# A change to a kernel

A Trainium2 kernel in raw Bass. Each change is traced through the code before it is run; then its result is given, and at the end why.

## The inputs

From the reference program:

~~~python
kernel_name = 'mk_conv_seq_d2_conv_nchw192_914bc8'
~~~

The reference program's inputs, by name, type and shape:

~~~text
x: float32 [8, 192, 64, 64]
L0_conv_ln_w: float32 [192]
L0_conv_ln_b: float32 [192]
L0_conv_in_proj_w: float32 [384, 192]
L0_conv_conv_w: float32 [192, 1, 3, 3]
L0_conv_conv_b: float32 [192]
L0_conv_x_proj_w: float32 [4, 20, 192]
L0_conv_dt_proj_w: float32 [4, 192, 12]
L0_conv_dt_proj_b: float32 [4, 192]
L0_conv_A_log: float32 [4, 192, 4]
L0_conv_Ds: float32 [4, 192]
L0_conv_out_norm_w: float32 [192]
L0_conv_out_norm_b: float32 [192]
L0_conv_out_proj_w: float32 [192, 192]
L1_conv_g_w: float32 [96, 192]
L1_conv_g_b: float32 [96]
L1_conv_theta_w: float32 [96, 192]
L1_conv_theta_b: float32 [96]
L1_conv_phi_w: float32 [96, 192]
L1_conv_phi_b: float32 [96]
L1_conv_W_w: float32 [192, 96]
L1_conv_W_b: float32 [192]
~~~

## The kernel

This version passes the check below. Parts that the changes do not touch are left out, as marked.

~~~python
from contextlib import ExitStack
import numpy as np
import concourse.bass as bass
from concourse import mybir
F32 = mybir.dt.float32
F32R = mybir.dt.float32r
ALU = mybir.AluOpType
ACT = mybir.ActivationFunctionType
AX = mybir.AxisListType
B, C, HH, WW = 8, 192, 64, 64
L = HH * WW
P = 128
R = C - P
NS, RANK, K = 4, 12, 4
O = 96
T = 512
NCH = L // T
RPC = T // WW
NX = RANK + 2 * NS
NT = NS + NS // 2
NP = NT // 2
LO = 32
PW = WW + 2
G = K * NCH
MT = L // P
MP = MT // 2
NU = 4 * NCH
ALOG_MAX = 85.0
V_LNW, V_LNB, V_CB, V_DS, V_ONW, V_ONB, V_WB = 0, 2, 4, 6, 14, 16, 18
V_A, V_TAP, V_TB, V_PB, NV = 20, 44, 62, 63, 64
def build(nc, nb, x, vec, w_in, w_x, w_dt, sel, fold, ident, w_out, w_att, gb, w_w, out):
# ... lines 32 to 34 left out
    with ctx:
        def sb(name, shape, dt=F32, where=ctx):
            return where.enter_context(nc.sbuf_tensor(name, shape, dt))
        def sem(name):
            return ctx.enter_context(nc.semaphore(name))
        pad0 = sb("pad0", [P, PW * PW])
        pad1 = sb("pad1", [P, PW * PW])
        gate = sb("gate", [P, 2, L])
# ... lines 43 to 70 left out
        ones = sb("ones", [P, P])
        padi = [pad0[:, :].rearrange("p (h w) -> p h w", w=PW), pad1[:, :].rearrange("p (h w) -> p h w", w=PW)]
        Y = [pad0, pad1]
        def chunk(t, c, order, lo=0, hi=P):
            if order == 0:
                return t[lo:hi, bass.ds(c * T, T)].rearrange("p (a b) -> p a b", b=WW)
            return t[lo:hi, 0:L].rearrange("p (h w) -> p w h", w=WW)[:, bass.ds(c * RPC, RPC), :]
        def flat(ap):
            return ap.rearrange("p (a b) -> p a b", b=WW)
# ... lines 80 to 89 left out
        db = sb("db", [R, T], where=lnx)
        sqa = sb("sqa", [P, T], where=lnx)
        sqb = sb("sqb", [R, T], where=lnx)
        lnv = sb("lnv", [P, T], where=lnx)
        rstd = sb("rstd", [P, T], where=lnx)
# ... lines 95 to 97 left out
        ob = sb("ob", [R, T], where=lnx)
        yt = sb("yt", [R, 2, T], where=lnx)
        phf = sb("phf", [O, T], where=lnx)
        zs = sb("zs", [P, 2, T], where=lnx)
# ... lines 102 to 127 left out
        ps = ctx.enter_context(nc.psum_tensor("ps", [P, 8, T], F32))
        rows = [nc.dram_tensor(f"rows{i}", [NS, T], F32, kind="Internal").ap() for i in range(2)]
# ... lines 130 to 133 left out
        def barrier(eng, b, n):
            eng.sem_inc(mark, 1)
            eng.drain().then_inc(stage_done, 1)
            eng.wait_ge(stage_done, b * (5 * stages) + (5 * (n + 1) + 5))
            eng.sem_inc(mark, 1)
        S = {n: sem(n) for n in (
            "consts_set", "dsum_set", "borders_set", "scan_set", "att_set", "thc_set", "mx_link",
            "x_loaded0", "x_loaded1", "x_free", "mean_ready", "dev_ready", "sq_ready", "var_ready", "rstd_ready",
            "scaled", "norm_ready", "z_ready", "xc_ready", "zs_ready", "gate_ready", "tap_ready",
            "conv_link", "conv_ready", "cs_ready", "u_ready",
            "xdbl_ready", "xd_ready", "xhi_ready", "xlo_ready", "dtpre_ready", "soft_ready", "res_ready", "sp_ready",
            "dt_ready", "du_ready", "dA_ready", "rows_saved", "b_loaded0", "b_loaded1", "cbc_ready", "dbu_ready", "scan_link",
            "hc_ready", "summed", "y0_added", "y1_added", "zero_h",
            "yt_ready", "mix_link", "gated_ready", "mixed", "x1_ready", "phi_ready", "phf_ready", "phh_ready", "phl_ready",
            "gt_ready", "gth_ready", "gtl_ready",
            "theta_ready", "thf_ready", "thh_ready", "thl_ready", "top_ready", "top_read", "nmx_ready", "shift_ready",
# ... lines 150 to 152 left out
        LOADS = [(vecs[:, :], vec), (win0[:, :], w_in[0:P]), (win1[:, :], w_in[P:C]), (wx0[:, :], w_x[0:P]), (wx1[:, :], w_x[P:2 * P]),
                 (wdt[:, :], w_dt), (foldw[:, :], fold), (eye[:, :], ident), (wo0[:, :], w_out[0:P]), (wo1[:, :], w_out[P:C]),
                 (wa0[:, :], w_att[0:P]), (wa1[:, :], w_att[P:C]), (gbr[:, :], gb), (ww[:, :], w_w), (gate[0:64, 0, 0:12 * P], sel)]
        NL = 16 * len(LOADS)
        def run_chunks(eng, b, body):
            def place(k, n):
                k, n = k + n // NCH, n % NCH
                return (k, n if k < 2 else NCH - 1 - n) if 0 <= k < K else None
            for k in range(K):
                for n in range(NCH):
                    body(k, n % 2, b * G + (k * NCH + n), place(k, n - 1), place(k, n), place(k, n + 1), place(k, n + 2))
        def run_project(eng, step):
            step(-1, 1, "n")
            step(0, 0, "np")
            step(1, 1, "np")
            step(2, 0, "npc")
            with eng.Fori(0, (NCH - 4) // 2) as cc:
                for e in range(2):
                    step(cc * 2 + (3 + e), (3 + e) % 2, "npcu")
            step(NCH - 1, 1, "pcu")
            step(NCH, 0, "cu")
            step(NCH + 1, 1, "cu")
            step(NCH + 2, 0, "u")
        def run_mix(eng, step):
            step(-1, 1, "n")
            step(0, 0, "np")
            with eng.Fori(0, (NCH - 4) // 2) as cc:
                for e in range(2):
                    step(cc * 2 + (1 + e), (1 + e) % 2, "np")
            step(NCH - 3, 1, "np")
            step(NCH - 2, 0, "np")
            step(NCH - 1, 1, "p")
        def run_attend(eng, attend):
            attend(0, 0, False, True)
            with eng.Fori(0, (NCH - 2) // 2) as cc:
                for e in range(2):
                    attend(cc * 2 + (1 + e), (1 + e) % 2, True, True)
            attend(NCH - 1, 1, True, False)
        TOPS = [0] + [2] * 7 + [3] * 6 + [0] * 2
        FIRST_TOP = [sum(TOPS[:m]) for m in range(MP)]
        assert sum(TOPS) == NU
        LAG = 2
        DEN_AT, RB_AT, WY_AT, WR_AT = 3, 4, 7, 9
        @block.sync
        def _(sp):
            for dst, src in LOADS:
                sp.dma_start(dst, src).then_inc(s_load, 16)
            sp.wait_ge(s_load, NL)
            barrier(sp, 0, -1)
            with sp.Fori(0, nb) as b:
                def loads(n):
                    with sp.Fori(0, NCH // 2) as cc:
                        for q in range(2):
                            i = (b * 2 + n) * NCH + cc * 2 + q
                            sp.wait_ge(S["x_free"], i + 1)
                            sl = bass.ds((cc * 2 + q) * T, T)
                            sp.dma_start(xa[:, q, :], xr[b, 0:P, sl]).then_inc(S[f"x_loaded{q}"], 16)
                            sp.dma_start(xb[:, q, :], xr[b, P:C, sl]).then_inc(S[f"x_loaded{q}"], 16)
                loads(0)
                barrier(sp, b, 0)
                def body(k, par, g, before, now, nxt, after):
                    sp.wait_ge(S["xd_ready"], g + 1)
                    sp.wait_ge(S["dbu_ready"], g * NP + 1)
                    sp.dma_start(rows[par], xd[RANK:RANK + NS, :]).then_inc(S["rows_saved"], 16)
                    sp.wait_ge(S["rows_saved"], g * 16 + 32)
                    whole = rows[par].rearrange("n t -> (n t)").unsqueeze(0).to_broadcast([P, NS * T])
                    sp.dma_start(bs[par][:, 0:2, :, :].rearrange("p q e t -> p (q e t)"), whole).then_inc(S[f"b_loaded{par}"], 16)
                    for half in range(2):
                        part = rows[par].rearrange("(e w) t -> w e t", w=2)[half:half + 1].to_broadcast([R, 2, T])
                        sp.dma_start(bs[par][half * R:half * R + R, 2, :, :], part).then_inc(S[f"b_loaded{par}"], 16)
                run_chunks(sp, b, body)
                barrier(sp, b, 1)
                loads(1)
                barrier(sp, b, 2)
                with sp.Fori(0, NCH) as c:
                    sp.wait_ge(S["fin_ready"], (b * NCH + c) * 2 + 4)
                    sl = bass.ds(c * T, T)
                    sp.dma_start(outr[b, 0:P, sl], fa[:, 0, :]).then_inc(S["out_stored"], 16)
                    sp.dma_start(outr[b, P:C, sl], fa[0:R, 1, :]).then_inc(S["out_stored"], 16)
                sp.wait_ge(S["out_stored"], b * (32 * NCH) + (32 * NCH + 32))
                barrier(sp, b, 3)
        @block.tensor
        def _(pe):
            mm = pe.matmul
            barrier(pe, 0, -1)
            def keep_clock(bank, n):
                for _ in range(n if bank else 0):
                    mm(ps[:, bank, :], selr[:, 0:P], selr[:, 0:T], start=True, stop=True)
            def mean_of(bank, a, r, s, spare):
                mm(ps[:, bank, :], avg[:, :], a, start=True, stop=False)
                keep_clock(spare, 1)
                mm(ps[:, bank, :], avg[0:R, :], r, start=False, stop=True).then_inc(S[s], 1)
                keep_clock(spare, 1)
            with pe.Fori(0, nb) as b:
                def two(bank, part):
                    w0 = slice(part * P, part * P + P)
                    mm(ps[:, bank, :], win0[:, w0], na[:, :], start=True, stop=False)
                    keep_clock(7, 1)
                    m = mm(ps[:, bank, :], win1[:, w0], nb_[:, :], start=False, stop=True)
                    return m
                def step(c, par, which):
                    i, j = b * NCH + c, b * NCH + (c + 1)
                    n = (b * 2) * NCH + (c + 1)
                    q = 1 - par
                    if "n" in which:
                        pe.wait_ge(S[f"x_loaded{q}"], (b * 2) * (16 * NCH) + (c + 1 - q) * 16 + 32)
                        mean_of(0, xa[:, q, :], xb[:, q, :], "mean_ready", 6)
                    if "p" in which:
                        pe.wait_ge(S["norm_ready"], i * 2 + 4)
                        pe.wait_ge(S["gate_ready"], i + 1)
                        two(4, 2)
                        keep_clock(6, 1)
                        two(5, 3).then_inc(S["z_ready"], 1)
                        keep_clock(6, 1)
                    if "n" in which:
                        pe.wait_ge(S["sq_ready"], n * 2 + 2)
                        mean_of(1, sqa[:, :], sqb[:, :], "var_ready", 6)
                    if "p" in which:
                        pe.wait_ge(S["tap_ready"], i * 2 + 2)
                        two(2, 0)
                        keep_clock(6, 1)
                        two(3, 1).then_inc(S["xc_ready"], 1)
                        keep_clock(6, 1)
                run_project(pe, step)
                barrier(pe, b, 0)
                def xdbl(k, c, g):
                    pe.wait_ge(S["xlo_ready"], g + 1)
                    order = k % 2
                    mm(flat(ps[0:64, 0, :]), wx0[:, k * 64:k * 64 + 64], chunk(u[:, 0], c, order), start=True, stop=False,
                       skip_group_check=True)
                    mm(flat(ps[0:64, 0, :]), wx1[:, k * 64:k * 64 + 64], chunk(u[:, 1], c, order), start=False,
                       stop=True, skip_group_check=True).then_inc(S["xdbl_ready"], 1)
                def dtproj(k, g):
                    pe.wait_ge(S["xd_ready"], g + 1)
                    pe.wait_ge(S["dt_ready"], g + 1)
                    for r in range(2):
                        m = mm(ps[:, 6 + r, :], wdt[:, (2 * k + r) * P:(2 * k + r + 1) * P], xd[:, :],
                               start=True, stop=True)
                    m.then_inc(S["dtpre_ready"], 1)
                def spread(q, par):
                    for e in range(2):
                        j = 2 * q + e
                        m = mm(ps[:, 4 + e, :], selr[:, j * P:(j + 1) * P], xhl[par][:, :], start=True, stop=True)
                    m.then_inc(S["cbc_ready"], 1)
                def sum_first(k, c, g):
                    pe.wait_ge(S["y0_added"], g + 1)
                    y = chunk((u[:, 0] if k == 0 else pad0), c, k % 2)
                    mm(flat(ps[:, 1, :]), (skip0 if k == 0 else eye)[:, :], y, start=True, stop=False)
                    pe.wait_ge(S["hc_ready"], g * NP + 4)
                    for e in range(2):
                        m = mm(ps[:, 1, :], eye[:, :], hc[:, 0, e, :], start=False, stop=False)
                    m.then_inc(S["summed"], 1)
                def sum_second(g):
                    pe.wait_ge(S["hc_ready"], g * NP + 5)
                    for e in range(2):
                        m = mm(ps[:, 1, :], eye[:, :], hc[:, 1, e, :], start=False, stop=(e == 1))
                    m.then_inc(S["summed"], 1)
                def sum_rest(k, c, g):
                    pe.wait_ge(S["y1_added"], g + 1)
                    pe.sem_inc(mark, 1)
                    y = chunk((u[:, 1] if k == 0 else pad1), c, k % 2, R, P)
                    mm(flat(ps[R:P, 0, :]), skip1[R:P, :] if k == 0 else eye[R:P, R:P], y, start=True, stop=False,
                       skip_group_check=True)
                    pe.wait_ge(S["hc_ready"], g * NP + 6)
                    for e in range(2):
                        m = mm(ps[R:P, 0, :], foldw[:, :], hc[:, 2, e, :], start=False, stop=(e == 1),
                               skip_group_check=True)
                    m.then_inc(S["summed"], 1)
                def body(k, par, g, before, now, nxt, after):
                    for q in range(NP):
                        s = g * NP + q
                        pe.wait_ge(S["hc_ready"], s + 3)
                        spread(q, par)
                        if q == 0 and after:
                            xdbl(*after, g + 2)
                        if q == 0 and before:
                            sum_second(g - 1)
                        if q == 1 and before:
                            sum_rest(*before, g - 1)
                        if q == 1 and after:
                            dtproj(after[0], g + 2)
                        if q == 2:
                            sum_first(*now, g)
                g_0 = b * G
                xdbl(0, 0, g_0)
                dtproj(0, g_0)
                xdbl(0, 1, g_0 + 1)
                dtproj(0, g_0 + 1)
                run_chunks(pe, b, body)
                sum_second(g_0 + G - 1)
                sum_rest(K - 1, 0, g_0 + G - 1)
                barrier(pe, b, 1)
                i_0 = b * NCH
                def theta_of(xa_, xb_):
                    mm(ps[0:O, 7, :], wa0[:, 0:O], xa_, start=True, stop=False)
                    mm(ps[0:O, 7, :], wa1[:, 0:O], xb_, start=False, stop=True).then_inc(S["theta_ready"], 1)
                def top(j, i, par, t, m, bank):
                    if j == 0:
                        pe.wait_ge(S["thh_ready"], i + 1)
                    pe.wait_ge(S["top_read"], i * NU + (j + 1))
                    mm(ps[:, bank, :], thc[par][0][0:O, t * P:(t + 1) * P], phh[0:O, bass.ds(m * T, T)],
                       start=True, stop=True).then_inc(S["top_ready"], 1)
                def early_top(c, t):
                    m = c - 1
                    if t == 0:
                        pe.wait_ge(S["phh_ready"], i_0 + c)
                        pe.wait_ge(S["thh_ready"], i_0 + 1)
                    pe.wait_ge(S["top_read"], i_0 * NU + m * 4 + (t + 1))
                    mm(ps[:, 6 + t % 2, :], thc[0][0][0:O, t * P:(t + 1) * P], phh[0:O, bass.ds(m * T, T)],
                       start=True, stop=True).then_inc(S["top_ready"], 1)
                def step(c, par, which):
                    i, j = b * NCH + c, b * NCH + (c + 1)
                    n = (b * 2 + 1) * NCH + (c + 1)
                    q = 1 - par
                    if "n" in which:
                        pe.wait_ge(S["yt_ready"], j + 1)
                        mean_of(0, pad0[:, bass.ds((c + 1) * T, T)], yt[:, q, :], "mean_ready", None)
                    if "p" in which:
                        pe.wait_ge(S["gated_ready"], i * 2 + 4)
                        for bank, lo, hi in ((2, 0, P), (3, P, C)):
                            mm(ps[0:hi - lo, bank, :], wo0[:, lo:hi], oa[:, :], start=True, stop=False)
                            m = mm(ps[0:hi - lo, bank, :], wo1[:, lo:hi], ob[:, :], start=False, stop=True)
                        m.then_inc(S["mixed"], 1)
                    if "n" in which:
                        pe.wait_ge(S["sq_ready"], n * 2 + 2)
                        mean_of(1, sqa[:, :], sqb[:, :], "var_ready", None)
                    early = "p" in which and not (isinstance(c, int) and c == 0)
                    if early:
                        early_top(c, 0)
                        early_top(c, 1)
                    if "p" in which:
                        pe.wait_ge(S["x1_ready"], i * 2 + 2)
                        pe.wait_ge(S["phl_ready"], i + 1)
                        mm(ps[0:O, 4, :], wa0[:, O:2 * O], na[:, :], start=True, stop=False)
                        mm(ps[0:O, 4, :], wa1[:, O:2 * O], nb_[:, :], start=False, stop=True)\
                            .then_inc(S["phi_ready"], 1)
                        if not early:
                            theta_of(na[:, :], nb_[:, :])
                        pe.wait_ge(S["gtl_ready"], i + 1)
                        for t in range(T // P):
                            dst = ps[:, 5, t * P:t * P + O]
                            mm(dst, na[:, t * P:(t + 1) * P], wa0[:, 2 * O:3 * O], start=True, stop=False)
                            mm(dst, nb_[:, t * P:(t + 1) * P], wa1[:, 2 * O:3 * O], start=False, stop=False)
                            m = mm(dst, ones[0:1, :], gbr[:, :], start=False, stop=True)
                        m.then_inc(S["gt_ready"], 1)
                    if early:
                        early_top(c, 2)
                        early_top(c, 3)
                run_mix(pe, step)
                barrier(pe, b, 2)
                def theta(c, i, before):
                    if before:
                        pe.wait_ge(S["fin_ready"], i * 2 - 2)
                    theta_of(pad0[:, bass.ds(c * T, T)], pad1[0:R, bass.ds(c * T, T)])
                def shift(i):
                    pe.wait_ge(S["nmx_ready"], i + 1)
                    for t in range(4):
                        q = mm(ps[O:O + 1, 7, t * P:(t + 1) * P], nmx[:, t:t + 1], eye[:, :], start=True, stop=True)
                    q.then_inc(S["shift_ready"], 1)
                def scores(mp, i, par):
                    s = i * MP + mp
                    if mp == 0:
                        pe.wait_ge(S["thc_ready"], i + 1)
                    pe.wait_ge(S["pf_ready"], s + 1)
                    for e in range(2):
                        m = 2 * mp + e
                        dst = ps[:, 2 * (mp % 2) + e, :]
                        kk = phh[:, m * P:(m + 1) * P]
                        mm(dst, kk, thc[par][0][:, :], start=True, stop=False)
                        mm(dst, phl[:, m * P:(m + 1) * P], thc[par][0][:, :], start=False, stop=False)
                        q = mm(dst, kk, thc[par][1][:, :], start=False, stop=True)
                    q.then_inc(S["st_ready"], 1)
                def weigh(mp, i):
                    s = i * MP + mp
                    pe.wait_ge(S["pl_ready"], s + 3)
                    if mp == 0:
                        pe.wait_ge(S["yraw_ready"], i + 1)
                    for e in range(2):
                        m = 2 * mp + e
                        dst = ps[0:O + 1, 4, :]
                        mm(dst, gth[:, m, :], ph[:, mp % 2, e, :], start=(m == 0), stop=False)
                        mm(dst, gtl[:, m, :], ph[:, mp % 2, e, :], start=False, stop=False)
                        q = mm(dst, gth[:, m, :], pl[:, mp % 2, e, :], start=False, stop=(m == MT - 1))
                    q.then_inc(S["pv_ready"], 1)
                def turn_den(i):
                    pe.wait_ge(S["yraw_ready"], i + 2)
                    for t in range(4):
                        q = mm(ps[:, 7, t:t + 1], yraw[O:O + 1, t * P:(t + 1) * P], ones[O:O + 1, 0:1],
                               start=True, stop=True)
                    q.then_inc(S["den_ready"], 1)
                def spread_den(i):
                    pe.wait_ge(S["rden_ready"], i + 1)
                    for t in range(4):
                        q = mm(ps[0:O, 7, t * P:(t + 1) * P], rbt[:, t, :], eye[:, :], start=True, stop=True)
                    q.then_inc(S["rb_ready"], 1)
                def output(i, part):
                    if part == 0:
                        pe.wait_ge(S["yn_ready"], i + 2)
                    else:
                        pe.wait_ge(S["fin_ready"], i * 2 + 3)
                    lo, hi = ((0, P), (P, C))[part]
                    mm(ps[0:hi - lo, 7, :], ww[:, lo:hi], yn[:, :], start=True, stop=True).then_inc(S["wy_ready"], 1)
                i_0 = b * NCH
                def attend(c, par, before, nxt):
                    i = i_0 + c
                    for mp in range(MP):
                        scores(mp, i, par)
                        if mp == 0 and nxt:
                            theta(c + 1, i + 1, before)
                        blocks = range(FIRST_TOP[mp], FIRST_TOP[mp] + TOPS[mp]) if nxt else ()
                        for j in blocks[:2]:
                            top(j, i + 1, 1 - par, j // (NU // 4), j % (NU // 4), 5 + j % 2)
                        if mp >= LAG:
                            weigh(mp - LAG, i)
                        elif before:
# ... lines 468 to 470 left out
                        if before:
# ... lines 472 to 479 left out
                            if mp == WR_AT:
                                output(i - 1, 1)
                        if nxt and mp == MP - 2:
                            if before:
                                pe.wait_ge(S["fin_ready"], i * 2 + 2)
# ... lines 485 to 498 left out
        def _(act):
            A = act.activation
# ... lines 501 to 506 left out
            with act.Fori(0, nb) as b:
                def squares(n):
                    act.wait_ge(S["dev_ready"], n * 2 + 2)
                    A(sqa[:, :], da[:, :], ACT.Square).then_inc(S["sq_ready"], 1)
                    A(sqb[:, :], db[:, :], ACT.Square).then_inc(S["sq_ready"], 1)
                def deviation(n):
                    act.wait_ge(S["var_ready"], n + 1)
                    A(lnv[:, :], ps[:, 1, :], ACT.Ln, bias=eps[:, :]).then_inc(S["rstd_ready"], 1)
                    act.wait_ge(S["rstd_ready"], n * 2 + 1)
                    A(rstd[:, :], lnv[:, :], ACT.Exp, scale=-0.5).then_inc(S["rstd_ready"], 1)
                def sigmoid(dst, src, name, at):
                    A(dst, src, ACT.Exp, scale=-1.0).then_inc(S[name], 1)
                    act.wait_ge(S[name], at + 1)
                    A(dst, dst, ACT.Ln, bias=1.0).then_inc(S[name], 1)
                    act.wait_ge(S[name], at + 2)
                    A(dst, dst, ACT.Exp, scale=-1.0).then_inc(S[name], 1)
                def step(c, par, which):
# ... lines 524 to 527 left out
                    if "u" in which:
                        w = b * NCH + (c - 3)
                        act.wait_ge(S["conv_ready"], w * 2 + 2)
                        act.wait_ge(S["u_ready"], w + 1)
                        sigmoid(cs[:, :, :], u[:, :, bass.ds((c - 3) * T, T)], "cs_ready", w * 3)
                    if "p" in which:
                        act.wait_ge(S["z_ready"], i + 1)
# ... lines 535 to 538 left out
                    if "p" in which:
                        act.wait_ge(S["xc_ready"], i + 1)
                        for r in range(2):
                            A(padi[r][:, bass.ds(c * RPC + 1, RPC), 1:1 + WW], flat(ps[:, 2 + r, :]), ACT.Copy)
                        for r in range(2):
                            A(u[:, r, bass.ds(c * T, T)], ps[:, 2 + r, :], ACT.Identity,
                              bias=vecs[:, V_CB + r:V_CB + r + 1],
                              scale=vecs[:, V_TAP + 9 * r + 4:V_TAP + 9 * r + 5]).then_inc(S["tap_ready"], 1)
# ... lines 547 to 549 left out
                def copy_xd(g):
                    act.wait_ge(S["xdbl_ready"], g + 1)
                    act.wait_ge(S["dtpre_ready"], g + 1)
                    act.wait_ge(S["rows_saved"], g * 16 + 16)
                    A(xd[0:NX, :], ps[0:NX, 0, :], ACT.Copy).then_inc(S["xd_ready"], 1)
                def copy_high(par, g):
                    act.wait_ge(S["cbc_ready"], g * NP + 1)
                    A(xhl[par][:, :], ps[0:64, 0, :], ACT.Copy).then_inc(S["xhi_ready"], 1)
                def soft_exp(g):
                    act.wait_ge(S["dtpre_ready"], g + 2)
                    A(za[:, :, :], ps[:, 6:8, :], ACT.Abs).then_inc(S["soft_ready"], 1)
                    act.wait_ge(S["soft_ready"], g * 4 + 1)
                    A(za[:, :, :], za[:, :, :], ACT.Exp, scale=-1.0).then_inc(S["soft_ready"], 1)
                def soft_log(par, g):
                    act.wait_ge(S["soft_ready"], g * 4 + 2)
                    A(ze[:, :, :], za[:, :, :], ACT.Identity, bias=1.0).then_inc(S["soft_ready"], 1)
                    act.wait_ge(S["du_ready"], g * 2)
                    A(dt[par][:, :, :], za[:, :, :], ACT.Ln, bias=1.0).then_inc(S["soft_ready"], 1)
                def decay(k, q, s, par, g):
                    if q == 0:
                        act.wait_ge(S["dt_ready"], g + 2)
                    for e in range(2):
                        j = 2 * q + e
                        act.wait_ge(S["scan_link"], s * 2 + (e + 5))
                        A(ps[:, 2 + e, :], dt[par][:, 0 if j < NS else 1, :], ACT.Exp,
                          scale=negA[:, k * NT + j:k * NT + j + 1]).then_inc(S["dA_ready"], 1)
                def add_y0(k, c, g):
                    act.wait_ge(S["summed"], g * NP + 5)
                    A(chunk(pad0, c, k % 2), flat(ps[:, 1, :]), ACT.Copy).then_inc(S["y0_added"], 1)
                def add_y1(k, c, g):
                    act.wait_ge(S["summed"], g * NP + 6)
                    A(chunk(pad1, c, k % 2, R, P), flat(ps[R:P, 0, :]), ACT.Copy).then_inc(S["y1_added"], 1)
                def body(k, par, g, before, now, nxt, after):
                    for q in range(NP):
# ... lines 584 to 586 left out
                        elif nxt:
                            decay(nxt[0], 0, s + 1, 1 - par, g + 1)
                        if q == 0 and nxt:
                            copy_high(1 - par, g + 1)
                        if q == 0 and after:
                            copy_xd(g + 2)
                        if q == 1 and before:
                            add_y0(*before, g - 1)
                        if q == 1 and after:
                            soft_exp(g + 2)
                        if q == 2 and before:
                            add_y1(*before, g - 1)
                        if q == 2 and after:
                            soft_log(par, g + 2)
                g_0 = b * G
# ... lines 602 to 613 left out
                def split_theta(i, par):
                    act.wait_ge(S["theta_ready"], i + 1)
                    A(thf[:, :], ps[0:O, 7, :], ACT.Identity, bias=vecs[0:O, V_TB:V_TB + 1])\
                        .then_inc(S["thf_ready"], 1)
                    act.wait_ge(S["thf_ready"], i + 1)
                    A(thc[par][0][0:O, :], thf[:, :], ACT.Copy).then_inc(S["thh_ready"], 1)
                def copy_rem(c, q):
                    A(yt[:, q, :], pad1[R:P, bass.ds(c * T, T)], ACT.Copy).then_inc(S["yt_ready"], 1)
                def step(c, par, which):
                    i, j = b * NCH + c, b * NCH + (c + 1)
# ... lines 624 to 627 left out
                    if "p" in which:
                        act.wait_ge(S["x1_ready"], i * 2 + 2)
                        A(pad0[:, bass.ds(c * T, T)], na[:, :], ACT.Copy)
                        A(pad1[0:R, bass.ds(c * T, T)], nb_[:, :], ACT.Copy)
                        act.wait_ge(S["phi_ready"], i + 1)
                        A(phf[:, :], ps[0:O, 4, :], ACT.Identity, bias=vecs[0:O, V_PB:V_PB + 1])\
                            .then_inc(S["phf_ready"], 1)
                        act.wait_ge(S["phf_ready"], i + 1)
                        A(phh[0:O, bass.ds(c * T, T)], phf[:, :], ACT.Copy).then_inc(S["phh_ready"], 1)
                        if not isinstance(c, int) or c + 2 < NCH:
                            copy_rem(c + 2, par)
                        act.wait_ge(S["gt_ready"], i + 1)
                        A(gth[:, bass.ds(c * 4, 4), 0:O], ps[:, 5, :].rearrange("p (t n) -> p t n", n=P)[:, :, 0:O],
                          ACT.Copy).then_inc(S["gth_ready"], 1)
                        act.wait_ge(S["phl_ready"], i + 2)
                        if isinstance(c, int) and c == 0:
                            split_theta(i, 0)
                copy_rem(0, 0)
# ... lines 646 to 648 left out
                def take_shift(i, par):
                    act.wait_ge(S["thl_ready"], i + 1)
                    act.wait_ge(S["shift_ready"], i + 1)
                    A(thc[par][0][O:O + 1, :], ps[O:O + 1, 7, :], ACT.Copy).then_inc(S["thc_ready"], 1)
                def read_sum(i):
                    act.wait_ge(S["pv_ready"], i * MP + (MP + 2))
                    act.wait_ge(S["yn_ready"], i + 1)
                    A(yraw[:, :], ps[0:O + 1, 4, :], ACT.Copy).then_inc(S["yraw_ready"], 1)
                i_0 = b * NCH
                def attend(c, par, before, nxt):
                    i = i_0 + c
                    for mp in range(MP):
                        s = i * MP + mp
                        if mp == MP - 1 and nxt:
                            take_shift(i + 1, 1 - par)
                        act.wait_ge(S["st_ready"], s + 1)
                        act.wait_ge(S["pl_ready"], s + 1)
                        A(pf[:, mp % 2, :, :], ps[:, 2 * (mp % 2):2 * (mp % 2) + 2, :], ACT.Exp)\
                            .then_inc(S["pf_ready"], 1)
                        if mp == 0 and nxt:
                            split_theta(i + 1, 1 - par)
                        if mp == LAG and before:
                            read_sum(i - 1)
                        act.wait_ge(S["pf_ready"], s + 3)
# ... lines 673 to 680 left out
        def _(pool):
# ... lines 682 to 686 left out
            with pool.Fori(0, nb) as b:
# ... lines 688 to 691 left out
                def step(c, par, which):
                    j = b * NCH + (c + 1)
                    if "u" in which:
                        w = b * NCH + (c - 3)
                        pool.wait_ge(S["cs_ready"], w * 3 + 3)
                        sl = bass.ds((c - 3) * T, T)
                        pool.tensor_tensor(u[:, :, sl], u[:, :, sl], cs[:, :, :], ALU.mult).then_inc(S["u_ready"], 1)
                    if "n" in which:
# ... lines 700 to 710 left out
                def residue(par, g):
                    pool.wait_ge(S["res_ready"], g + 1)
                    pool.wait_ge(S["soft_ready"], g * 4 + 4)
                    pool.tensor_tensor(dt[par][:, :, :], dt[par][:, :, :], ze[:, :, :], ALU.subtract).then_inc(S["sp_ready"], 1)
                def times_u(k, c, par, g):
                    pool.wait_ge(S["dt_ready"], g + 2)
                    pool.wait_ge(S["dbu_ready"], g * NP + 4)
                    for r in range(2):
                        m = pool.tensor_tensor(flat(du[:, r, :]), flat(dt[par][:, r, :]), chunk(u[:, r], c, k % 2), ALU.mult)
                        m.then_inc(S["du_ready"], 1)
                    pool.wait_ge(S["du_ready"], g * 2 + 4)
                def drive(q, s, par, g):
                    if q == 0:
                        pool.wait_ge(S[f"b_loaded{par}"], (g - par) * 24 + 48)
                    pool.wait_ge(S["scan_link"], s * 2 + 2)
                    r = 0 if 2 * q < NS else 1
                    pool.tensor_tensor(dbu[:, q, :, :], bs[par][:, q, :, :],
                                       du[:, r:r + 1, :].to_broadcast([P, 2, T]), ALU.mult).then_inc(S["dbu_ready"], 1)
                def body(k, par, g, before, now, nxt, after):
                    for q in range(NP):
                        s = g * NP + q
                        if q == 0:
                            drive(2, s + 2, par, g)
                        elif nxt:
                            drive(q - 1, s + 2, 1 - par, g + 1)
                        if q == 0 and nxt:
                            times_u(*nxt, 1 - par, g + 1)
                        if q == 2 and after:
                            residue(par, g + 2)
                g_0 = b * G
# ... lines 741 to 755 left out
        def _(dve):
            TT, TS, STT = dve.tensor_tensor, dve.tensor_scalar, dve.scalar_tensor_tensor
            dve.wait_ge(s_load, NL)
            TS(negA[:, :], vecs[:, V_A:V_A + K * NT], ALOG_MAX, None, ALU.min).then_inc(S["consts_set"], 1)
            for r in range(2):
                dve.tensor_reduce(dsum[:, r:r + 1], vecs[:, V_DS + 4 * r:V_DS + 4 * r + 4], AX.X, ALU.add)\
                    .then_inc(S["dsum_set"], 1)
            dve.wait_ge(S["dsum_set"], 2)
            TS(skip0[:, :], eye[:, :], dsum[:, 0:1], None, ALU.mult)
            TS(skip1[R:P, :], eye[R:P, R:P], dsum[R:P, 1:2], None, ALU.mult)
            dve.wait_ge(S["consts_set"], 2)
            TS(negA[:, :], negA[:, :], -1.0, None, ALU.mult)
            for name, n in (("x_free", 2), ("fin_ready", 2), ("gated_ready", 2), ("norm_ready", 2), ("gate_ready", 1), ("tap_ready", 2), ("u_ready", 1),
                            ("xlo_ready", 1), ("dt_ready", 1), ("hc_ready", 3), ("cbc_ready", 4), ("summed", 3), ("y0_added", 1),
# ... lines 770 to 774 left out
            def link(ins, name, n):
                ins.then_inc(S[name], 1)
                dve.wait_ge(S[name], n)
            with dve.Fori(0, nb) as b:
                def deviate(n, srca, srcb):
                    dve.wait_ge(S["mean_ready"], n + 1)
                    TT(da[:, :], srca, ps[:, 0, :], ALU.subtract).then_inc(S["dev_ready"], 1)
                    TT(db[:, :], srcb, ps[0:R, 0, :], ALU.subtract).then_inc(S["dev_ready"], 1)
                FIRST_TAPS = 7
                def convolve(c, part):
                    w = b * NCH + c
                    for n in (range(FIRST_TAPS), range(FIRST_TAPS, 8))[part]:
                        t = n if n < 4 else n + 1
                        dy, dx = t // 3, t % 3
                        for r in range(2):
                            acc = chunk(u[:, r], c, 0)
                            src = padi[r][:, bass.ds(c * RPC + dy, RPC), dx:dx + WW]
                            if n > 0:
                                dve.wait_ge(S["conv_link"], w * 14 + (2 * n - 1 + r))
                            STT(acc, src, vecs[:, V_TAP + 9 * r + t:V_TAP + 9 * r + t + 1], acc, ALU.mult, ALU.add)\
                                .then_inc(S["conv_link" if n < 7 else "conv_ready"], 1)
                def step(c, par, which):
                    i, j = b * NCH + c, b * NCH + (c + 1)
# ... lines 798 to 804 left out
                    if "c" in which:
                        dve.wait_ge(S["borders_set"], b * 8 + 8)
                        if isinstance(c, int) and c > NCH:
                            dve.wait_ge(S["tap_ready"], (b * NCH + (c - 2)) * 2 + 4)
                        else:
                            dve.wait_ge(S["tap_ready"], (b * NCH + (c - 1)) * 2 + 4)
                        convolve(c - 2, 0)
# ... lines 812 to 815 left out
                    if "p" in which:
                        dve.wait_ge(S["zs_ready"], i * 3 + 3)
                        TT(gate[:, :, bass.ds(c * T, T)], ps[:, 4:6, :], zs[:, :, :], ALU.mult)\
                            .then_inc(S["gate_ready"], 1)
                    if "c" in which:
# ... lines 821 to 827 left out
                def low_half(par, g):
                    dve.wait_ge(S["xhi_ready"], g + 1)
                    TT(xhl[par][LO:LO + 32, :], ps[LO:LO + 32, 0, :], xhl[par][LO:LO + 32, :].bitcast(F32),
                       ALU.subtract).then_inc(S["xlo_ready"], 1)
                def residue(g):
                    dve.wait_ge(S["soft_ready"], g * 4 + 3)
                    STT(ze[:, :, :], ze[:, :, :], -1.0, za[:, :, :], ALU.add, ALU.subtract).then_inc(S["res_ready"], 1)
                def softplus(par, g):
                    dve.wait_ge(S["sp_ready"], g + 1)
                    STT(dt[par][:, :, :], ps[:, 6:8, :], 0.0, dt[par][:, :, :], ALU.max, ALU.add).then_inc(S["dt_ready"], 1)
                def scans(k, q, s):
                    step = -1 if k >= 2 else 1
                    end = T - 1 if step == 1 else 0
                    dve.wait_ge(S["dbu_ready"], s + 5)
                    for e in range(2):
                        j = 2 * q + e
                        dve.wait_ge(S["dA_ready"], s * 2 + (e + 1))
                        dve.tensor_tensor_scan(h[:, j, ::step], ps[:, 2 + e, ::step], dbu[:, q, e, ::step],
                                               h[:, j, end:end + 1], ALU.mult, ALU.add)\
                            .then_inc(S["scan_link"], 1)
                def times_c(q, s):
                    dve.wait_ge(S["scan_link"], s * 2 + 8)
                    dve.wait_ge(S["cbc_ready"], s + 5)
                    dve.wait_ge(S["summed"], s + 1)
                    TT(hc[:, q, :, :], h[:, 2 * q:2 * q + 2, :], ps[:, 4:6, :], ALU.mult).then_inc(S["hc_ready"], 1)
                def body(k, par, g, before, now, nxt, after):
                    for q in range(NP):
                        s = g * NP + q
                        scans(k, q, s)
                        if q == 0 and nxt:
                            low_half(1 - par, g + 1)
                        times_c(q, s)
                        if q == 0 and nxt:
                            softplus(1 - par, g + 1)
                        if q == 2 and after:
                            residue(g + 2)
                    if nxt and nxt[0] != k:
                        end = T - 1 if nxt[0] < 2 else 0
                        dve.wait_ge(S["hc_ready"], g * NP + (NP + 3))
                        dve.sem_inc(mark, 1)
# ... lines 868 to 879 left out
                def low_theta(i, par):
                    dve.wait_ge(S["thh_ready"], i + 1)
                    TT(thc[par][1][0:O, :], thf[:, :], thc[par][0][0:O, :].bitcast(F32), ALU.subtract)\
                        .then_inc(S["thl_ready"], 1)
                def early_top(m, t, col, bank):
                    dve.wait_ge(S["top_ready"], i_0 * NU + m * 4 + (t + 1))
                    dve.tensor_reduce(mx[:, t, col:col + 1], ps[:, bank, :], AX.X, ALU.max).then_inc(S["top_read"], 1)
                def step(c, par, which):
                    i, j = b * NCH + c, b * NCH + (c + 1)
                    n = (b * 2 + 1) * NCH + (c + 1)
                    if "n" in which:
                        dve.wait_ge(S["gated_ready"], j * 2 + 2)
                        deviate(n, pad0[:, bass.ds((c + 1) * T, T)], yt[:, 1 - par, :])
                    if "p" in which:
                        dve.wait_ge(S["mixed"], i + 1)
# ... lines 895 to 899 left out
                        dve.sem_inc(S["x_free"], 1)
                        early = not (isinstance(c, int) and c == 0)
                        if early:
                            early_top(c - 1, 0, 1 + par, 6)
                            early_top(c - 1, 1, 1 + par, 7)
                    if "n" in which:
# ... lines 906 to 911 left out
                        link(TS(db[:, :], db[:, :], vecs[0:R, V_ONW + 1:V_ONW + 2], vecs[0:R, V_ONB + 1:V_ONB + 2],
                                ALU.mult, ALU.add), "mix_link", at + 4)
                        sl = bass.ds((c + 1) * T, T)
                        TT(oa[:, :], da[:, :], gate[:, 0, sl], ALU.mult).then_inc(S["gated_ready"], 1)
                        TT(ob[:, :], db[:, :], gate[0:R, 1, sl], ALU.mult).then_inc(S["gated_ready"], 1)
                    if "p" in which:
                        sl = bass.ds(c * T, T)
                        dve.wait_ge(S["phh_ready"], i + 1)
                        TT(phl[0:O, sl], phf[:, :], phh[0:O, sl].bitcast(F32), ALU.subtract)\
                            .then_inc(S["phl_ready"], 1)
                        dve.wait_ge(S["gth_ready"], i + 1)
                        gs = bass.ds(c * 4, 4)
                        TT(gtl[:, gs, 0:O], ps[:, 5, :].rearrange("p (t n) -> p t n", n=P)[:, :, 0:O],
                           gth[:, gs, 0:O].bitcast(F32), ALU.subtract).then_inc(S["gtl_ready"], 1)
                        if early:
# ... lines 927 to 930 left out
                            TT(mx[:, :, 0:1], mx[:, :, 0:1], mx[:, :, 1 + par:2 + par], ALU.max)\
                                .then_inc(S["mx_link"], 1)
                        else:
                            low_theta(i, 0)
                run_mix(dve, step)
                barrier(dve, b, 2)
                def top(j, i):
                    dve.wait_ge(S["top_ready"], i * NU + (j + 1))
                    t, m = j // (NU // 4), j % (NU // 4)
                    dve.tensor_reduce(mx[:, t, m:m + 1], ps[:, 5 + j % 2, :], AX.X, ALU.max)\
                        .then_inc(S["top_read"], 1)
                def negate(i, first=False):
                    dve.wait_ge(S["top_read"], i * NU + NU + 2)
                    if first:
                        dve.wait_ge(S["mx_link"], i + NCH)
                        dve.tensor_reduce(nmx[:, :], mx[:, :, 0:4], AX.X, ALU.max, negate=True)\
                            .then_inc(S["nmx_ready"], 1)
                    else:
                        dve.wait_ge(S["shift_ready"], i)
                        dve.tensor_reduce(nmx[:, :], mx[:, :, :], AX.X, ALU.max, negate=True)\
                            .then_inc(S["nmx_ready"], 1)
                def low_exp(mp, s):
                    dve.wait_ge(S["ph_ready"], s + 1)
                    TT(pl[:, mp % 2, :, :], pf[:, mp % 2, :, :], ph[:, mp % 2, :, :].bitcast(F32), ALU.subtract)\
                        .then_inc(S["pl_ready"], 1)
                def invert(i):
                    dve.wait_ge(S["den_ready"], i + 1)
                    dve.reciprocal(rcol[:, :], ps[:, 7, 0:4]).then_inc(S["inv_link"], 1)
                    dve.wait_ge(S["inv_link"], i + 1)
                    for t in range(4):
                        m = TS(rbt[:, t, :], ones[:, 0:O], rcol[:, t:t + 1], None, ALU.mult)
                    m.then_inc(S["rden_ready"], 1)
                def divide(i):
                    dve.wait_ge(S["rb_ready"], i + 1)
                    TT(yn[:, :], yraw[0:O, :], ps[0:O, 7, :], ALU.mult).then_inc(S["yn_ready"], 1)
                def finish(c, i, part):
                    dve.wait_ge(S["wy_ready"], i * 2 + (part + 1))
                    if part == 0:
                        dve.wait_ge(S["out_stored"], i * 32 + 32)
                    hi = (P, R)[part]
                    STT(fa[0:hi, part, :], ps[0:hi, 7, :], vecs[0:hi, V_WB + part:V_WB + part + 1],
                        (pad0, pad1)[part][0:hi, bass.ds(c * T, T)], ALU.add, ALU.add).then_inc(S["fin_ready"], 1)
                i_0 = b * NCH
                def attend(c, par, before, nxt):
                    i = i_0 + c
                    for mp in range(MP):
                        if mp == 1 and nxt:
                            low_theta(i + 1, 1 - par)
                        if nxt:
                            for j in range(FIRST_TOP[mp], FIRST_TOP[mp] + TOPS[mp]):
                                top(j, i + 1)
                            if mp > 0 and FIRST_TOP[mp] == NU and FIRST_TOP[mp - 1] < NU:
                                negate(i + 1)
                        low_exp(mp, i * MP + mp)
# ... lines 985 to 1005 left out
def kernel(x, L0_conv_ln_w, L0_conv_ln_b, L0_conv_in_proj_w, L0_conv_conv_w, L0_conv_conv_b, L0_conv_x_proj_w,
           L0_conv_dt_proj_w, L0_conv_dt_proj_b, L0_conv_A_log, L0_conv_Ds, L0_conv_out_norm_w, L0_conv_out_norm_b,
           L0_conv_out_proj_w, L1_conv_g_w, L1_conv_g_b, L1_conv_theta_w, L1_conv_theta_b, L1_conv_phi_w,
           L1_conv_phi_b, L1_conv_W_w, L1_conv_W_b, _nb=B, _run=None):
    f = lambda a: np.ascontiguousarray(np.asarray(a))
    rem2 = lambda a: np.concatenate([a[..., P:C], a[..., P:C]], -1)
    vec = np.zeros((P, NV), np.float32)
    def put(col, v, twice=False):
        v = f(v)
        vec[:, col] = v[:P]
        vec[:, col + 1] = rem2(v)
    for col, v in ((V_LNW, L0_conv_ln_w), (V_LNB, L0_conv_ln_b), (V_CB, L0_conv_conv_b), (V_ONW, L0_conv_out_norm_w),
                   (V_ONB, L0_conv_out_norm_b), (V_WB, L1_conv_W_b)):
        put(col, v)
    ds, al, cw = f(L0_conv_Ds), f(L0_conv_A_log), f(L0_conv_conv_w).reshape(C, 9)
    for k in range(K):
        vec[:, V_DS + k], vec[:, V_DS + 4 + k] = ds[k, :P], rem2(ds[k])
        for n in range(NS):
            vec[:, V_A + k * NT + n] = al[k, :P, n]
# ... lines 1025 to 1034 left out
    for k in range(K):
        w_x[:C, 64 * k:64 * k + NX] = w_x[:C, 64 * k + LO:64 * k + LO + NX] = xp[k].T
        both = np.concatenate([dp[k].T, np.zeros((2 * NS, C), np.float32), db[k][None]], 0)
        w_dt[:, 2 * k * P:(2 * k + 1) * P], w_dt[:, (2 * k + 1) * P:(2 * k + 2) * P] = both[:, :P], rem2(both)
    sel = np.zeros((64, 2 * NT, P), np.float32)
    for w in range(2):
        for j in range(NT):
            for p in range(P):
                n = j if j < NS else 2 * (j - NS) + p // R
                sel[RANK + w * NS + n, w * NT + j, p] = sel[LO + RANK + w * NS + n, w * NT + j, p] = 1.0
    arrays = {
# ... lines 1046 to 1048 left out
        "w_att": np.concatenate([f(L1_conv_theta_w).T, f(L1_conv_phi_w).T, f(L1_conv_g_w).T], 1),
        "gb": f(L1_conv_g_b)[None], "w_w": f(L1_conv_W_w).T,
    }
    arrays = {f"in_{n}": np.ascontiguousarray(a) for n, a in arrays.items()}
# ... lines 1053 to 1055 left out
    aps = [nc.dram_tensor(n, a.shape, F32, kind="ExternalInput").ap() for n, a in arrays.items()]
    res = nc.dram_tensor("out", [_nb, C, HH, WW], F32, kind="ExternalOutput").ap()
# ... lines 1058 to 1062 left out
~~~

## The check

Each version is built for the chip and then run in the instruction-level simulator with its race detector on. The run must end, and the outputs must be finite and agree with the reference within bounds. A version can fail by a data race, a semaphore race, a deadlock, NaN or inf, wrong values, a read of memory that it has not written, or a refusal by the build. The simulator fills memory that was never written with NaN and refuses most reads of bytes that still belong to an earlier tile.

## Change 1, to the kernel above

~~~diff
--- before.py
+++ after.py
@@ -236,7 +236,7 @@
             mm = pe.matmul
             barrier(pe, 0, -1)
             def keep_clock(bank, n):
-                for _ in range(n if bank else 0):
+                for _ in range(n):
                     mm(ps[:, bank, :], selr[:, 0:P], selr[:, 0:T], start=True, stop=True)
             def mean_of(bank, a, r, s, spare):
                 mm(ps[:, bank, :], avg[:, :], a, start=True, stop=False)
@@ -366,16 +366,22 @@
                     q = 1 - par
                     if "n" in which:
                         pe.wait_ge(S["yt_ready"], j + 1)
-                        mean_of(0, pad0[:, bass.ds((c + 1) * T, T)], yt[:, q, :], "mean_ready", None)
+                        if not (isinstance(c, int) and c < 1):
+                            pe.wait_ge(S["phf_ready"], i)
+                        mean_of(0, pad0[:, bass.ds((c + 1) * T, T)], yt[:, q, :], "mean_ready", 4)
                     if "p" in which:
                         pe.wait_ge(S["gated_ready"], i * 2 + 4)
+                        if not (isinstance(c, int) and c < 1):
+                            pe.wait_ge(S["phf_ready"], i)
                         for bank, lo, hi in ((2, 0, P), (3, P, C)):
                             mm(ps[0:hi - lo, bank, :], wo0[:, lo:hi], oa[:, :], start=True, stop=False)
+                            keep_clock(4, 1)
                             m = mm(ps[0:hi - lo, bank, :], wo1[:, lo:hi], ob[:, :], start=False, stop=True)
                         m.then_inc(S["mixed"], 1)
+                        keep_clock(4, 1)
                     if "n" in which:
                         pe.wait_ge(S["sq_ready"], n * 2 + 2)
-                        mean_of(1, sqa[:, :], sqb[:, :], "var_ready", None)
+                        mean_of(1, sqa[:, :], sqb[:, :], "var_ready", 4)
                     early = "p" in which and not (isinstance(c, int) and c == 0)
                     if early:
                         early_top(c, 0)
@@ -394,6 +400,8 @@
                             mm(dst, na[:, t * P:(t + 1) * P], wa0[:, 2 * O:3 * O], start=True, stop=False)
                             mm(dst, nb_[:, t * P:(t + 1) * P], wa1[:, 2 * O:3 * O], start=False, stop=False)
                             m = mm(dst, ones[0:1, :], gbr[:, :], start=False, stop=True)
+                            if "n" in which:
+                                keep_clock(0, 1)
                         m.then_inc(S["gt_ready"], 1)
                     if early:
                         early_top(c, 2)
~~~

### Trace

1. The hunks in order.
- `keep_clock` loops `n` times whatever the bank; bank 0 and `None` no longer mean zero trips. It writes `ps[:, bank, :]` and reads `selr`.
- Mix `step`, "n": a wait `phf_ready >= i` unless `c` is an int below 1. `mean_of(0, ..)` now has spare bank 4.
- Mix "p": the same wait; a spare matmul into bank 4 between the two halves of each output product in banks 2 and 3, and one more after `mixed`.
- Mix "n": the variance `mean_of(1, ..)` has spare bank 4.
- Mix "p", g loop: when "n" is also in `which`, a spare matmul into bank 0 after each of the four `t` products, before `m.then_inc(S["gt_ready"], 1)`.

2. `None` callers. `ps[:, None, :]` would now be built if `None` still arrived. The printed `mean_of` calls pass 6, 6, 4, 4; the `keep_clock` calls in `two` and the project step pass 7 and 6. No printed caller passes `None`. Parts of `attend` are left out and are not guessed at.

3. The spare operand: is `selr` still alive during mix? It is read in project (`keep_clock`) and in scan by `spread` (`selr[:, j * P:(j + 1) * P]`). Its source is loaded once, before `Fori(0, nb)`, into `gate[0:64, 0, 0:12 * P]`, which the project stage then overwrites with gate values. So `selr` must hold its contents across mix and attend for the next `b`, and cannot share bytes with stage-local tensors. Its declaration is left out. Columns 0:512 lie within the 1536 that `spread` reaches for `j` up to 5 and within `sel`'s 12*128. A 128-column stationary operand and a 512-column fp32 output fill one bank, which is legal.

4. Bank 4 against the phi read. PE writes phi by `mm(ps[0:O, 4, :], ..)`; ACT reads it by `A(phf[:, :], ps[0:O, 4, :], ..)` and increments `phf_ready` once per chunk. ACT's own `wait_ge(S["phf_ready"], i + 1)` directly after chunk i's increment fits an unseeded count: after chunk i it is i+1.
 NCH = 4096/512 = 8. `run_mix` gives c = -1 "n"; 0 "np"; 1..4 in the Fori; 5, 6 "np"; 7 "p".
 - c = -1, b = 0: no wait; spare matmuls go to bank 4 before any phi of this b. The earlier bank 4 users (`spread`, read by `times_c`) are behind barrier 1.
 - c = 0: no wait; still no phi in flight. Its phi comes later in the same step.
 - c = 1: i = 1, `phf_ready >= 1` means phi of chunk 0 has been read. The spare writes follow.
 - c = 4: waits for 4, chunk 3 read. In the Fori `c` is not an int, so the wait is emitted.
 - c = 7: "p" only; the second wait, 7, covers chunk 6.
 For b = 1, c = 1: i = 9, and 8 + 1 increments are reached at chunk 0 of that b.
 Inside a step all bank 4 spares come before phi, and phi's first matmul has `start=True`, so it overwrites. No spare into bank 4 follows phi until the next step's wait. The bank conflict named in the Trainium skill's PSUM page needs two engines in one bank and quadrant at once; ACT's increment on completion closes that.

5. Can the new wait form a cycle? At step c PE waits for ACT's phf of chunk c-1 before issuing the mean of chunk c+1. ACT needs `x1_ready` and `phi_ready` of chunk c-1; PE issued that phi in step c-1. PE already waits there for `yt_ready >= j + 1`, that is copies of chunks 0..c+1. The copy of chunk c+1 is `copy_rem(c + 2, par)` in ACT's step c-1, after its `phf_ready` increment. At c = 1 that is chunk 2, made in ACT step 0 after phf of chunk 0. For c >= 1 with "n", the old wait therefore already demands what the new one asks. At c = 7 no `yt_ready` wait is present, but chunk 6's phf depends only on PE's step 6 and DVE's earlier `x1_ready`. No cycle arises.

6. Can different increments meet the wait? The printed increment of `phf_ready` is ACT's alone, in queue order, and phi of chunk i is issued by PE only after the wait for i. The count cannot run past i at that point.

7. Bank 0 in the g loop. It holds the mean for chunk c+1, read by DVE's `deviate`: `TT(da.., ps[:, 0, :])` and `TT(db.., ps[0:R, 0, :])`, with two `dev_ready` increments. Is that read over before the first bank 0 spare? ACT's `squares(n)` waits `dev_ready >= n * 2 + 2` and then raises `sq_ready` twice. PE waits `sq_ready >= n * 2 + 2` in the "n" part before reaching the g loop.
 Numbers: b = 0, c = 0: n = 8 + 1 = 9, wait 20. Chunks n = 0..9 give 20 increments, so both squares of n = 9, and hence both `deviate` reads, are done. At c = 4, n = 13, wait 28 = 14 * 2. At c = 6, n = 15, wait 32.
 The guard `if "n" in which` confines the spares to steps where that wait stands; step 7 emits none. The mean's accumulation had already ended with `stop=True`. The next step's `mean_of(0)` starts with `start=True` on the same engine, and the Trainium skill says matmuls start and complete in program order, so the spare product does not enter the mean. The later use of the mean goes through `da`; the rest of the normalisation is partly left out.

8. Broken accumulation groups? Spares in bank 4 stand between halves in banks 0, 1, 2 and 3; those in bank 0 stand between products in bank 5. The PSUM page says a starting matmul clears bits only in its own 2 KiB bank. No open group shares a bank with a spare.

9. `gt_ready`. `m` stays bound to the `gbr` matmul at t = 3, because `keep_clock` discards its results. The increment goes on that matmul although a spare was issued after it. It signals the last bank 5 write, which is what ACT and DVE read; the trailing spare touches bank 0 only. The form differs from the other printed places, where the increment is added before the next instruction is built, but it is made on the instruction object.

10. The trailing spare after `mixed` writes bank 4 while DVE reads banks 2 and 3: different banks. `early_top` keeps to 6 and 7. After step 7 comes barrier 2, so attend's use of bank 4 in `weigh` meets no spare in flight.

11. Weighing. The riskiest access is the bank 0 spare in the g loop, closed by `pe.wait_ge(S["sq_ready"], n * 2 + 2)`; next is the bank 4 spare, closed by `pe.wait_ge(S["phf_ready"], i)`. No fault was found. What remains open is the late `then_inc` and unseen lines. The forecast is that the version passes.

Verdict before the run: it passes the check (chance of passing: 88 in 100).

### Result

The version passed the check. It also gave the right result on a Trainium2 chip.

## Why change 1 passed

A near version failed with a data race:

~~~text
PsumBankConflict: PSUM bank conflict (core 0): PE WRITE(ps) and the earlier Activation READ(ps) both use PSUM bank 4, partitions 0-31, and nothing orders them: the earlier instruction is Activation instruction #637 and engine PE is only synchronized with Activation instructions through #634.
Prior Instruction I-7656 : ACT Activation wait:S[phi_ready]>=R[Activation_tmp_4926] out=[dt.float32@phf_set:[[512, 96], [1, 512]]] in=[dt.float32@ps_set+2048:[[4096, 96], [1, 512]], dt.float32@vecs_set+63:[[64, 96], [1, 1]], 1, 0] func=ActivationFunctionType.Identity  update:S[phf_ready]++1
[cut]
~~~

From that version to this one:

~~~diff
--- before.py
+++ after.py
@@ -372,4 +372,6 @@
                     if "p" in which:
                         pe.wait_ge(S["gated_ready"], i * 2 + 4)
+                        if not (isinstance(c, int) and c < 1):
+                            pe.wait_ge(S["phf_ready"], i)
                         for bank, lo, hi in ((2, 0, P), (3, P, C)):
                             mm(ps[0:hi - lo, bank, :], wo0[:, lo:hi], oa[:, :], start=True, stop=False)
~~~

The weakest place is the last mix step, `step(NCH - 1, 1, "p")`. Spare matmuls write PSUM bank 4, where ACT reads phi of the previous chunk with `A(phf[:, :], ps[0:O, 4, :], ...)`.

For c = 1 to 6 the "n" part has already waited for `phf_ready >= i`, so the copy in the "p" part adds nothing. Step 7 has no "n". Its old wait, `gated_ready`, counts DVE products made in DVE's step 6 before DVE waits for `phh_ready` of chunk 6, so it says nothing about ACT's read. The line that orders it is the wait in "p": `pe.wait_ge(S["phf_ready"], i)`, asking for 7 when b = 0, the read of chunk 6.

The near version lacks only that line. Its message names a PE write and the ACT read that increments `phf_ready`, both in bank 4, partitions 0-31, and says nothing orders them. It names no step; by the code the step is c = 7.

The deciding rule comes from the PSUM page and the message: two engines may not touch one bank and quadrant unordered. The bank 0 spares are held by `pe.wait_ge(S["sq_ready"], n * 2 + 2)` and the "n" guard. The near version was not run on a chip; this one gave the right result there.

The trace in hindsight. The forecast was right. Step 4 decided it, with "c = 7: "p" only; the second wait, 7, covers chunk 6"; step 5 added that step 7 has no `yt_ready` wait. One number in step 3 is false: with `j` up to 5, `spread` reaches 6 * 128 = 768 columns of `selr`, not 1536, which is the width of `sel`; columns 0:512 lie within both, so the step's conclusion stands. Recounted: step 7's waits of 20, 28 and 32 for n = 9, 13 and 15 hold, as does i = 9 for b = 1, c = 1 in step 4. Step 11 ranked the bank 0 spare above the bank 4 one; the near run broke at bank 4. Step 3 rested on the left-out declaration of `selr`, and step 5's claim about `yt_ready` on left-out starting counts. The pass settles the lifetime of `selr` and the late `then_inc` of step 9 for this check.

To carry over. When filler matmuls are put into a PSUM bank that another engine reads, check every form of the pipelined step, the last shortened one above all, for a wait on that read before the first filler; a wait placed in one stage's branch is absent where that stage is dropped.
